# A change to a kernel

A Trainium2 kernel in raw Bass. Each change is traced through the code before it is run; then its result is given, and at the end why.

## The inputs

From the reference program:

~~~python
kernel_name = 'mk_xattn_ffn_d1_seqx_r2_e5b600'
~~~

The reference program's inputs, by name, type and shape:

~~~text
x: float32 [16, 224, 512]
ctx_768: float32 [16, 750, 384]
mask_BxS2_bk0: bool [16, 750]
L0_xattn_W_q: float32 [512, 512]
L0_xattn_W_k: float32 [384, 512]
L0_xattn_W_v: float32 [384, 512]
L0_xattn_W_o: float32 [512, 512]
L0_xattn_b_o: float32 [512]
L0_ffn_Wr: float32 [512, 8]
L0_ffn_W1: float32 [8, 512, 2048]
L0_ffn_W2: float32 [8, 2048, 512]
~~~

## The kernel

This version passes the check below. Parts that the changes do not touch are left out, as marked.

~~~python
from contextlib import ExitStack
import concourse.bass as bass
from concourse import mybir
F32 = mybir.dt.float32
F32R = mybir.dt.float32r
I32 = mybir.dt.int32
U32 = mybir.dt.uint32
U8 = mybir.dt.uint8
ALU = mybir.AluOpType
ACT = mybir.ActivationFunctionType
AX = mybir.AxisListType
B, S, D = 16, 224, 512
SK, DC = 750, 384
H, DH = 8, 64
E, F = 8, 2048
NTOK = B * S
CAP = 1120
R = 112
NT = NTOK // R
KC = 125
KA, KB = 128, 64
NKEY = KA + KB
DCH, CCH = D // 128, DC // 128
# ... lines 24 to 27 left out
NPAIR = B // 2
TP = 4
CAPT = (CAP + 127) // 128
BLK = 3
# ... lines 32 to 35 left out
def f32(ap):
    return ap.bitcast(F32)
# ... lines 38 to 43 left out
def preamble(nc, T, A):
    with ExitStack() as ctx:
# ... lines 46 to 48 left out
        sem = lambda n: ctx.enter_context(nc.semaphore(n))
# ... lines 50 to 53 left out
        def _(sp):
# ... lines 55 to 57 left out
        def _(pool):
            pool.memset(T["ident"][:], 0.0).then_inc(cleared, 1)
# ... lines 60 to 66 left out
        def _(dve):
# ... lines 68 to 80 left out
        def _(pe):
# ... lines 82 to 98 left out
def load_bias(sp, T, A):
    sp.dma_start(T["bias"][:], A["bo"].rearrange("(a n) -> a n", a=1).partition_broadcast(R)).then_inc(T["b_in"], 16)
    sp.dma_start(T["wr"][:], A["wr"].rearrange("(c p) n -> p c n", p=128)).then_inc(T["b_in"], 16)
# ... lines 102 to 105 left out
PARTS = {"wk": (0, CCH), "wq": (CCH, DCH), "wv": (CCH + DCH, CCH), "wo": (2 * CCH + DCH, DCH)}
WCH = 2 * (CCH + DCH)
def chunks_before(name):
    return PARTS[name][0] + PARTS[name][1]
NU = 16
def order(text):
    named = []
    for word in text.split():
        kind = word.rstrip("-0123456789")
# ... lines 115 to 134 stand in the diff
""")
PE_FIRST = order("""
    s0 s1 q1 s2 k1 v0 s3 t0 v1 s4 t1 o0 v2 s5 t2 o1 v3 q2 s6 t3 o2 k2 s7 t4 o3 q3 s8 t5 o4 k3
    s9 t6 fc0 o5 s10 t7 fc1 o6 fx0 s11 t8 o7 fc2 fx1 s12 t9 o8 fx2 s13 t10 o9 fx3 s14 t11 o10 k0 s15 t12 q0 o11
""")
ACT_FIRST = order("""
    s0 w7 s1 w8 q1 w9 s2 k1 v0 t0 s3 v1 t1 s4 o0 w10 v2 t2 s5 o1 w11 v3 q2 t3 s6 o2 w12 k2 t4 s7 o3 w13 q3 t5 s8 o4 k3
    t6 s9 fc0 o5 t7 s10 fc1 o6 fx0 t8 s11 o7 fc2 fx1 t9 s12 o8 fx2 t10 s13 o9 fx3 t11 s14 o10 k0 t12 s15 q0 o11
""")
DVE_FIRST = order("""
    s0 w7 s1 w8 q1 w9 s2 k1 v0 s3 t0 v1 s4 t1 o0 w10 v2 fs0 fs1 s5 t2 o1 w11 v3 fs2 fs3 q2 fa0 s6 t3 o2 w12 k2 s7 t4 o3 w13 q3
    fp0 fp1 s8 t5 o4 k3 fp2 fp3 s9 t6 fc0 o5 s10 t7 fc1 o6 fx0 s11 t8 o7 fc2 fx1 s12 t9 o8 fx2 s13 t10 o9 fx3 s14 t11 o10 k0
    s15 t12 mb0 q0 o11
# ... lines 148 to 157 stand in the diff
        return first
    if nxt is None:
        return end
    return middle if nxt else [x for x in middle if x not in OF_NEXT]
def pe_steps(prev, nxt):
    return steps(prev, nxt, PE_FIRST, PE_STEPS, PE_END)
def act_steps(prev, nxt):
    return steps(prev, nxt, ACT_FIRST, ACT_STEPS, ACT_END)
# ... lines 166 to 168 left out
    return steps(prev, nxt, POOL_FIRST, POOL_STEPS, [])
PRO_ORDER = order("fc0 fc1 fc2 fx0 fx1 fx2 fx3 k0 q0")
SPLIT_AT = {("fx", 0): "wk", ("k", 0): "wq"}
def ring_order(prev, nxt):
# ... lines 173 to 178 stand in the diff
        return NPRO
    if isinstance(p, int) and p == NPAIR:
        return NITER * (NPAIR - 1) + len(ring_order(True, False))
    return NITER * p
def attention_short(nc, T, A):
    with ExitStack() as ctx:
        def sb(name, shape, dt=F32):
            return ctx.enter_context(nc.sbuf_tensor(name, shape, dt))
        def psum(name):
            return ctx.enter_context(nc.psum_tensor(name, [128, 512], F32))
        def sem(name):
            return ctx.enter_context(nc.semaphore(name))
# ... lines 191 to 194 left out
        xT = [sb(f"xT_{k}", [128, DCH, TP * R], F32R) for k in ("hi", "lo")]
        cT = [sb(f"cT_{k}", [128, CCH, TP * 128], F32R) for k in ("hi", "lo")]
        qz = [[sb(f"q{h}_{k}", [128, 2, TP * R], F32R) for k in ("hi", "lo")] for h in range(2)]
# ... lines 198 to 201 left out
        P = sb("probs", [R, 4, 2, 2 * NKEY])
        pT = [sb(f"pT_{k}", [128, 2, 2 * S], F32R) for k in ("hi", "lo")]
        oT = [sb(f"oT_{k}", [128, HP, TP * R], F32R) for k in ("hi", "lo")]
        x2T = sb("x2T", [128, DCH, TP * R])
        w_raw = sb("w_raw", [128, 2, D])
# ... lines 207 to 213 stand in the diff
        psS, psT = [psum("psS0"), psum("psS1")], [psum("psT0"), psum("psT1")]
        psO, psJ = [psum("psO0"), psum("psO1")], [psum("psJ0"), psum("psJ1")]
        m_in, xr_in = sem("m_in"), sem("xr_in")
        x2_out, xn2_out = sem("x2_out"), sem("xn2_out")
        proj_mm, proj_hi, proj_done = sem("proj_mm"), sem("proj_hi"), sem("proj_done")
        s_mm, masked, exped, recip, normed = sem("s_mm"), sem("masked"), sem("exped"), sem("recip"), sem("normed")
        t_mm, pt_hi, pt_lo = sem("t_mm"), sem("pt_hi"), sem("pt_lo")
        o_mm, o_hi, o_lo = sem("o_mm"), sem("o_hi"), sem("o_lo")
        st1_done, var1, eps1, rs1_done, xn_done = sem("st1_done"), sem("var1"), sem("eps1"), sem("rs1_done"), sem("xn_done")
# ... lines 223 to 228 stand in the diff
            v = A["mask"].rearrange("(q b) k -> q b k", b=2)[bass.ds(p, 1)]
            return v[:, b, SK - NKEY:SK].partition_broadcast(R)
        def index(p, prev, nxt, kind, i):
            return (PRO_ORDER if p is None else ring_order(prev, nxt)).index((kind, i))
        def ring(p, prev, nxt, kind, i):
            return index(p, prev, nxt, kind, i) + (0 if p is None else ring_start(p))
        def bank(p, prev, nxt, kind, i):
            first = 0 if p is None or not isinstance(p, int) else ring_start(p)
            return psJ[(first + index(p, prev, nxt, kind, i)) % 2]
# ... lines 238 to 244 stand in the diff
            return src[b * KB:(b + 1) * KB, 0:HP * DH].rearrange("p (a d) -> p a d", d=DH)
        def rest_home(of, i, half):
            h = i - 1
            return of[half * KB:(half + 1) * KB, :, half ^ h, h, :]
        def last_of(p, prev, nxt, *jobs):
            return max(index(p, prev, nxt, *job) for job in jobs) + 1 + ring_start(p)
# ... lines 251 to 268 left out
        def _(sp):
# ... lines 270 to 272 left out
            def load_ahead(p):
                sp.wait_ge(proj_mm, ring_start(p) - 2)
# ... lines 275 to 277 left out
            def rows_out(p, prev, nxt):
                sp.wait_ge(proj_done, ring(p, prev, nxt, "wo", TP - 1) + 1)
# ... lines 280 to 305 left out
        def _(pool):
            def rstd(n, var_sem, mv, rs, e_sem, out_sem, cols):
                pool.wait_ge(var_sem, n)
                nc.gpsimd.tensor_tensor(rs, mv, T["eps"][0:R, 0:cols], ALU.add).then_inc(e_sem, 1)
# ... lines 310 to 315 left out
            def iteration(p, prev, nxt):
                for kind, i in pool_steps(prev, nxt):
# ... lines 318 to 327 left out
                    else:
                        if i == 0:
                            pool.wait_ge(xr_in, 16 * p + 16)
                            if not prev:
                                pool.wait_ge(T["b_in"], 32)
                        nc.gpsimd.tensor_tensor(xr[:, i, :], xr[:, i, :], T["bias"][:], ALU.add).then_inc(biased, 1)
# ... lines 334 to 341 left out
            with pool.Fori(1, NPAIR - 1) as p:
                iteration(p, True, True)
            iteration(NPAIR - 1, True, False)
            for t in range(TP):
                tail_ln(NPAIR, t)
        @block.scalar
        def _(act):
            def split_hi(p, prev, nxt, kind, i):
                act.wait_ge(proj_mm, ring(p, prev, nxt, kind, i) + 1)
# ... lines 351 to 356 stand in the diff
                    nc.scalar.activation(va[0][:, i // 3, :, 0:64], v_half(src, 0), ACT.Copy)
                    nc.scalar.activation(va[0][:, i // 3, :, 128:192], v_half(src, 1), ACT.Copy).then_inc(proj_hi, 1)
                elif kind == "v":
                    nc.scalar.activation(rest_home(vb[0], i, 0), rest_half(src, 0), ACT.Copy)
                    nc.scalar.activation(rest_home(vb[0], i, 1), rest_half(src, 1), ACT.Copy).then_inc(proj_hi, 1)
                elif kind == "q":
                    for h in range(2):
                        nc.scalar.activation(qz[h][0][own[h], i % 2, :], src[own[h], 0:TP * R], ACT.Copy)
                    for h in range(2):
                        a = nc.scalar.activation(qz[h][0][own[1 - h], i % 2, :], src[own[h], 0:TP * R], ACT.Copy)
                    a.then_inc(proj_hi, 1)
                else:
                    nc.scalar.activation(kz[0][own[0], i % 2, :], src[own[0], 0:2 * NKEY], ACT.Copy)
                    for piece in range(2):
                        a = nc.scalar.activation(second_k(kz[1][own[1], i % 2, :], piece), first_k(src[own[1], 0:2 * NKEY], piece), ACT.Copy)
                    a.then_inc(proj_hi, 1)
            def split_weight(c):
                act.wait_ge(w_in[c % NS], 16 * (c // NS + 1))
                nc.scalar.activation(T["w_hi"][:, c, :], ring_slots[c % NS], ACT.Copy).then_inc(w_hi, 1)
            def iteration(p, prev, nxt):
                for kind, i in act_steps(prev, nxt):
                    if kind in SPLIT:
# ... lines 379 to 386 left out
                    elif kind == "t":
                        act.wait_ge(t_mm, NU * p + i + 1)
                        n = turned_cols(i)
                        nc.scalar.activation(pT[0][:, i % 2, 0:n], psT[i % 2][:, 0:n], ACT.Copy).then_inc(pt_hi, 1)
                    elif kind == "o" and i % 2:
                        hp, b, _ = unit(i)
                        act.wait_ge(o_mm, NU // 2 * p + i // 2 + 1)
                        nc.scalar.activation(oT[0][:, hp, b * S:(b + 1) * S], psO[i // 2 % 2][:, 0:S], ACT.Copy).then_inc(o_hi, 1)
                    elif kind == "w":
                        split_weight(i)
            for kind, i in PRO_ORDER:
                if (kind, i) in SPLIT_AT:
                    at, n = PARTS[SPLIT_AT[kind, i]]
                    for c in range(at, at + n):
                        split_weight(c)
                if kind == "q":
# ... lines 403 to 408 stand in the diff
            iteration(NPAIR, True, None)
        @block.vector
        def _(dve):
            def split_lo(p, prev, nxt, kind, i):
                dve.wait_ge(proj_hi, hi_count(p, prev, nxt, kind, i))
# ... lines 414 to 419 stand in the diff
                    nc.vector.tensor_tensor(va[1][:, i // 3, :, 0:64], v_half(src, 0), f32(va[0][:, i // 3, :, 0:64]), ALU.subtract)
                    a, h, o = v_half(src, 1), va[0][:, i // 3, :, 128:192], va[1][:, i // 3, :, 128:192]
                elif kind == "v":
                    nc.vector.tensor_tensor(rest_home(vb[1], i, 0), rest_half(src, 0), f32(rest_home(vb[0], i, 0)), ALU.subtract)
                    a, h, o = rest_half(src, 1), rest_home(vb[0], i, 1), rest_home(vb[1], i, 1)
                elif kind == "q":
                    nc.vector.tensor_tensor(qz[0][1][0:64, i % 2, :], src[0:64, 0:TP * R], f32(qz[0][0][0:64, i % 2, :]), ALU.subtract)
                    a, h, o = src[64:128, 0:TP * R], qz[1][0][64:128, i % 2, :], qz[1][1][64:128, i % 2, :]
                else:
                    nc.vector.tensor_tensor(kz[0][64:128, i % 2, :], src[0:64, 0:2 * NKEY], f32(kz[0][0:64, i % 2, :]), ALU.subtract)
                    moved = [first_k(src[64:128, 0:2 * NKEY], 0), second_k(kz[1][64:128, i % 2, :], 0), second_k(kz[1][0:64, i % 2, :], 0)]
                    nc.vector.tensor_tensor(moved[2], moved[0], f32(moved[1]), ALU.subtract)
                    a, h, o = first_k(src[64:128, 0:2 * NKEY], 1), second_k(kz[1][64:128, i % 2, :], 1), second_k(kz[1][0:64, i % 2, :], 1)
                nc.vector.tensor_tensor(o, a, f32(h), ALU.subtract).then_inc(proj_done, 1)
# ... lines 434 to 451 left out
            def mask_bias(n):
                dve.wait_ge(m_in, 32 * n)
                nc.vector.tensor_scalar(mb[:, :, 0:NKEY], m_sb[:], 1.0, BIG, ALU.subtract, ALU.mult).then_inc(mbias, 1)
                nc.vector.tensor_scalar(mb[:, :, NKEY:], m_sb[:, :, 0:KA], 1.0, BIG, ALU.subtract, ALU.mult).then_inc(mbias, 1)
                dve.wait_ge(mbias, 2 * n)
            def tail_stats(p, prev, nxt, t):
                at = ring(p, prev, nxt, "wo", t) + 1
                dve.wait_ge(proj_mm, at)
                if t == 0:
                    dve.wait_ge(biased, TP * p)
                nc.vector.tensor_tensor(xr[:, t, :], bank(p, prev, nxt, "wo", t)[0:R, :], xr[:, t, :], ALU.add).then_inc(proj_done, 1)
                dve.wait_ge(proj_done, at)
# ... lines 464 to 466 left out
            def tail_apply(p, t):
                dve.wait_ge(rs2_done, TP * p - TP + t + 1)
                nc.vector.tensor_scalar(xn2[:, t, :], xr[:, t, :], mv2[:, t, 0:1], rs2[:, t:t + 1],
                                        ALU.subtract, ALU.mult).then_inc(xn2_done, 1)
            def split_weight(c):
                dve.wait_ge(w_hi, c + 1)
                nc.vector.tensor_tensor(T["w_lo"][:, c, :], ring_slots[c % NS], f32(T["w_hi"][:, c, :]),
                                        ALU.subtract).then_inc(w_lo, 1)
            def iteration(p, prev, nxt):
                for kind, i in dve_steps(prev, nxt):
                    if kind in SPLIT:
                        split_lo(p, prev, nxt, kind, i)
                    elif kind == "s":
                        held(dve, passed, s_mm, NU * p + i + 1)
                        b = (i // 2) % 2
                        for it in range(2):
                            s = nc.vector.tensor_tensor_reduce(
                                out=probs(i)[:, it, :], in0=psS[i % 2][0:R, it * NKEY:(it + 1) * NKEY], in1=mb[:, b, mask_order(half(i))],
                                scale=SCALE, scalar=BIG, op0=ALU.add, op1=ALU.min, accum_out=nmax[:, i % 4, it:it + 1])
                        s.then_inc(masked, 1)
                    elif kind == "t":
                        dve.wait_ge(pt_hi, NU * p + i + 1)
                        n = turned_cols(i)
                        nc.vector.tensor_tensor(pT[1][:, i % 2, 0:n], psT[i % 2][:, 0:n], f32(pT[0][:, i % 2, 0:n]),
                                                ALU.subtract).then_inc(pt_lo, 1)
                    elif kind == "o" and i % 2:
                        hp, b, _ = unit(i)
                        dve.wait_ge(o_hi, NU // 2 * p + i // 2 + 1)
                        nc.vector.tensor_tensor(oT[1][:, hp, b * S:(b + 1) * S], psO[i // 2 % 2][:, 0:S],
                                                f32(oT[0][:, hp, b * S:(b + 1) * S]), ALU.subtract).then_inc(o_lo, 1)
# ... lines 497 to 502 left out
                    elif kind == "mb":
                        held(dve, passed, masked, NU * p + NU)
                        mask_bias(p + 2)
                    elif kind == "wo":
# ... lines 507 to 520 stand in the diff
                        nc.vector.tensor_copy(
                            T["logits"][:, :, bass.ds(p * TP - TP, TP)].rearrange("p e t -> p t e"),
                            src[0:R, TP * R:TP * R + TP * E].rearrange("p (t e) -> p t e", e=E)).then_inc(proj_done, 1)
                    elif kind == "w":
                        split_weight(i)
# ... lines 526 to 528 left out
            for kind, i in PRO_ORDER:
                if (kind, i) == ("fc", 2):
                    for t in range(TP):
                        front_apply(1, t)
                if (kind, i) == ("k", 0):
                    mask_bias(1)
                if (kind, i) in SPLIT_AT:
                    at, n = PARTS[SPLIT_AT[kind, i]]
                    for c in range(at, at + n):
# ... lines 538 to 543 stand in the diff
            iteration(NPAIR, True, None)
        @block.tensor
        def _(pe):
            ident = T["ident"]
            def product(out, stationary, moving, n, first=True, last=True):
                for c in range(n):
                    for j, (a, b) in enumerate(((0, 0), (0, 1), (1, 0))):
                        mm = nc.tensor.matmul(out, stationary(a, c), moving(b, c), start=first and c == 0 and j == 0,
                                              stop=last and c == n - 1 and j == 2, skip_group_check=True)
# ... lines 553 to 557 left out
            def proj(p, prev, nxt, kind, i, n):
                at = ring(p, prev, nxt, kind, i)
                out = bank(p, prev, nxt, kind, i)
                if p is not None or at >= 2:
                    pe.wait_ge(proj_done, at - 1)
# ... lines 563 to 566 left out
                if kind == "fx":
                    pe.wait_ge(xn_done, n)
                    for t in range(TP):
                        mm = nc.tensor.transpose(out[:, t * R:(t + 1) * R], x_sb[:, t, i * 128:(i + 1) * 128], ident[0:R, 0:R])
                elif kind == "fc":
                    pe.wait_ge(c_in, C_LOADS * n)
                    for j in range(TP):
                        mm = nc.tensor.transpose(out[:, j * 128:(j + 1) * 128], c_sb[:, j, i * 128:(i + 1) * 128], ident[:])
# ... lines 575 to 580 left out
                elif kind == "q":
                    if i == 0:
                        pe.wait_ge(proj_done, ring(p, prev, nxt, "fx", DCH - 1) + 1)
                    mm = product(out[:, 0:TP * R], lambda k, c: wq[k][:, c, i * 128:(i + 1) * 128], lambda k, c: xT[k][:, c, :], DCH)
                elif kind == "k":
                    if i == 0:
                        pe.wait_ge(proj_done, ring(p, prev, nxt, "fc", CCH - 1) + 1)
# ... lines 588 to 593 left out
                    mm = product(out[0:R, :], lambda k, c: oT[k][:, c, i * R:(i + 1) * R], lambda k, c: wo[k][:, c, :], HP)
                elif kind == "tt":
                    pe.wait_ge(xn2_done, TP * p - TP + i + 1)
                    for c in range(DCH):
                        mm = nc.tensor.transpose(out[:, c * R:(c + 1) * R], xn2[:, i, c * 128:(c + 1) * 128], ident[0:R, 0:R])
# ... lines 599 to 605 stand in the diff
                    hp, b, h = unit(i)
                    early = not prev and i < 2
                    if kind == "s":
                        if i == 0:
                            pe.wait_ge(proj_done, ring_start(p))
                        elif i % 4 == 0:
                            pe.wait_ge(proj_done, last_of(p, prev, nxt, ("q", hp), ("k", hp)))
                        if not early:
                            pe.wait_ge(masked, NU * p + i - 1)
                        for it in range(2):
                            at = b * S + it * R
                            for k in range(2):
                                mm = nc.tensor.matmul(psS[i % 2][0:R, it * NKEY:(it + 1) * NKEY], qz[h][k][:, hp % 2, at:at + R],
                                                      kz[h][:, hp % 2, b * NKEY:(b + 1) * NKEY], start=k == 0, stop=k == 1,
                                                      skip_group_check=True)
                        mm.then_inc(s_mm, 1)
                    elif kind == "t":
# ... lines 623 to 625 left out
                        for it in range(2):
                            mm = nc.tensor.transpose(psT[i % 2][:, it * R:(it + 1) * R], P[:, i // 2 % 4, it, keys_a(half(i))], ident[0:R, 0:R])
                        if h:
                            for it in range(2):
                                mm = nc.tensor.transpose(psT[i % 2][:, S + it * R:S + (it + 1) * R],
                                                         P[:, i // 2 % 4, it, KA:2 * KA], ident[0:R, 0:R])
                        mm.then_inc(t_mm, 1)
                    elif kind == "o":
                        pe.wait_ge(pt_lo, NU * p + i + 1)
                        if i == 0:
                            pe.wait_ge(proj_done, last_of(p, prev, nxt, ("v", 0)))
                        if i == 1:
                            pe.wait_ge(proj_done, last_of(p, prev, nxt, ("v", 1), ("v", 2)))
                        if i == 2:
                            pe.wait_ge(proj_done, last_of(p, prev, nxt, ("v", 3)))
# ... lines 641 to 643 left out
                        mm = product(out, lambda k, c: va[k][:, b, hp, h * DH:h * DH + 128], lambda k, c: pT[k][:, i % 2, 0:S], 1,
                                     first=h == 0, last=False)
                        if h:
                            mm = product(out, lambda k, c: vb[k][:, hp, b, :, :], lambda k, c: pT[k][:, i % 2, S:2 * S], 1, first=False)
                            mm.then_inc(o_mm, 1)
                    elif kind in RINGED:
                        proj(p, prev, nxt, kind, i, p + 2)
                    elif kind == "lt":
# ... lines 652 to 665 stand in the diff
            iteration(NPAIR, True, None)
GSTEPS = 5 + 2 * H + 2
def general_order():
    out = [("xT", c, 0) for c in range(DCH)] + [("cT", c, 0) for c in range(CCH)] + [("v", j, 0) for j in range(SK // KC)]
    for h in range(H):
# ... lines 671 to 673 left out
    for it in range(2):
        out += [("oT", 0, it), ("wo", 0, it), ("x2T", 0, it), ("lg", 0, it)]
    return out
def attention_general(nc, T, A):
    with ExitStack() as ctx:
        def sb(name, shape, dt=F32):
            return ctx.enter_context(nc.sbuf_tensor(f"g_{name}", shape, dt))
        def sem(name):
            return ctx.enter_context(nc.semaphore(f"g_{name}"))
        NK, HALF = SK // KC, SK // 2
# ... lines 684 to 688 left out
        xT, cT = sb("xT", [128, DCH, 2 * R]), sb("cT", [128, CCH, SK])
        qT, kT, v_sb = sb("qT", [DH, 2 * R]), sb("kT", [DH, SK]), sb("v", [KC, NK, D])
        pT, o_sb, oT, x2T = sb("pT", [KC, NK, R]), sb("o", [R, 2, D]), sb("oT", [128, DCH, R]), sb("x2T", [128, DCH, R])
        nmin, ssum = sb("nmin", [R, 3]), sb("ssum", [R, 2])
        st, mv, rs = sb("st", [R, 2, 6]), sb("mv", [R, 2, 2]), sb("rs", [R, 2])
        ps = [ctx.enter_context(nc.psum_tensor(f"g_ps{i}", [128, 512], F32)) for i in range(2)]
# ... lines 695 to 704 left out
        def _(sp):
# ... lines 706 to 726 left out
        def _(pool):
            def rstd(n, cols, v, r):
                pool.wait_ge(var, n)
                nc.gpsimd.tensor_tensor(r, v, T["eps"][0:R, 0:cols], ALU.add).then_inc(eps, 1)
# ... lines 731 to 737 left out
        def _(act):
# ... lines 739 to 743 left out
        def _(dve):
            dve.sem_inc(taken, 1)
            dve.wait_ge(T["b_in"], 32)
            with dve.Fori(0, B) as b:
# ... lines 748 to 760 left out
                for it in range(2):
                    nc.vector.tensor_scalar(x_sb[:, it, :], x_sb[:, it, :], mv[:, it, 0:1], rs[:, it:it + 1],
                                            ALU.subtract, ALU.mult).then_inc(xn_done, 1)
# ... lines 764 to 766 left out
                for n, (kind, i, it) in enumerate(ORDER):
# ... lines 768 to 771 left out
                    if kind == "xT":
                        last = nc.vector.tensor_copy(xT[:, i, :], ps[0][:, 0:2 * R])
                    elif kind == "cT":
                        nc.vector.tensor_copy(cT[:, i, 0:HALF], ps[0][:, 0:HALF])
                        last = nc.vector.tensor_copy(cT[:, i, HALF:SK], ps[1][:, 0:HALF])
                    elif kind == "v":
                        last = nc.vector.tensor_copy(v_sb[:, i, :], ps[0][0:KC, :])
                    elif kind == "q":
                        last = nc.vector.tensor_copy(qT[:], ps[0][0:DH, 0:2 * R])
                    elif kind == "k":
                        nc.vector.tensor_copy(kT[:, 0:HALF], ps[0][0:DH, 0:HALF])
                        last = nc.vector.tensor_copy(kT[:, HALF:SK], ps[1][0:DH, 0:HALF])
                    elif kind == "s":
# ... lines 785 to 793 left out
                        last = nc.vector.tensor_scalar(P[:], P[:], ssum[:, 1:2], None, ALU.mult)
                    elif kind == "pT":
                        for k in range(2):
                            last = nc.vector.tensor_copy(pT[:, k * NK // 2:(k + 1) * NK // 2, :],
                                                         ps[k][0:KC, 0:NK // 2 * R].rearrange("p (c r) -> p c r", r=R))
                    elif kind == "o":
                        last = nc.vector.tensor_copy(o_sb[:, it, i * DH:(i + 1) * DH], ps[0][0:R, 0:DH])
                    elif kind == "oT":
                        last = nc.vector.tensor_copy(oT[:], ps[0][:, 0:DCH * R].rearrange("p (c r) -> p c r", r=R))
                    elif kind == "wo":
                        nc.vector.tensor_tensor(xr[:, it, :], ps[0][0:R, :], xr[:, it, :], ALU.add).then_inc(x2_done, 1)
# ... lines 805 to 808 left out
                        nc.vector.tensor_scalar(xn2[:, it, :], xr[:, it, :], mv[:, it, 0:1], rs[:, it:it + 1],
                                                ALU.subtract, ALU.mult).then_inc(xn2_done, 1)
                    elif kind == "x2T":
                        last = nc.vector.tensor_copy(x2T[:], ps[0][:, 0:DCH * R].rearrange("p (c r) -> p c r", r=R))
                    else:
                        last = nc.vector.tensor_copy(T["logits"][:, :, bass.ds(2 * b + it, 1)].rearrange("p e o -> p (e o)"),
                                                     ps[0][0:R, 0:E])
                    if kind != "wo":
                        last.then_inc(taken, 1)
                assert done[0] == GSTEPS
        @block.tensor
        def _(pe):
            ident = T["ident"]
# ... lines 822 to 826 left out
            pe.wait_ge(T["b_in"], 32)
            with pe.Fori(0, B) as b:
                for n, (kind, i, it) in enumerate(ORDER):
                    pe.wait_ge(taken, 1 + TAKEN * b + sum(k != "wo" for k, _, _ in ORDER[:n]))
# ... lines 831 to 893 left out
def split_pair_hi(act, nc, T, e, pair, j):
    act.wait_ge(T["w_in"][pair % 2], 32 * (WPAIRS // 2 * e + pair // 2 + 1))
    nc.scalar.activation(piece(T, 0, pair, j), staged(T, pair, j), ACT.Copy).then_inc(T["w_hi_done"], 1)
def split_pair_lo(engine, T, e, pair, j):
    engine.wait_ge(T["w_hi_done"], PIECES * (WPAIRS * e + pair) + j + 1)
    engine.tensor_tensor(piece(T, 1, pair, j), staged(T, pair, j), f32(piece(T, 0, pair, j)), ALU.subtract).then_inc(T["w_lo_done"], 1)
def select(dve, nc, T, W, then):
    rank, red, eq, sel = W["rank"], W["red"], W["eq"], W["sel"]
    src = T["logits"]
# ... lines 903 to 912 left out
def gates(dve, nc, T, then, shifted, exped):
    z, red = T["z"], T["gate_red"]
    then(nc.vector.tensor_reduce(red[:, 0, :], over_experts(T["logits"][:]), AX.X, ALU.max))
    nc.vector.tensor_tensor(z, T["logits"][:], each_expert(red[:, 0, :]), ALU.subtract).then_inc(shifted, 1)
# ... lines 917 to 924 left out
def ranks_before(dve, nc, T, then, marks):
    before = T["before"]
    then(nc.vector.tensor_tensor_scan(flat(before[:]), flat(T["not_first"][:]), flat(T["keep"][:]), 0.0, ALU.mult, ALU.add))
    nc.vector.tensor_tensor(before[:], before[:], T["keep"][:], ALU.subtract).then_inc(marks, 1)
# ... lines 929 to 931 left out
    nc.tensor.matmul(pos, T["after"][:], flat(T["keep"][:]), start=True, stop=False)
    nc.tensor.matmul(pos, T["ones_m"][:], flat(T["before"][:]), start=False, stop=True).then_inc(placed, 1)
def router(nc, T, A):
    with ExitStack() as ctx:
        def sb(name, shape, dt=F32):
            return ctx.enter_context(nc.sbuf_tensor(name, shape, dt))
        def sem(name):
            return ctx.enter_context(nc.semaphore(name))
# ... lines 940 to 947 left out
        ps = ctx.enter_context(nc.psum_tensor("count_ps", [128, 512], F32))
# ... lines 949 to 952 left out
        def _(sp):
# ... lines 954 to 957 left out
        def _(pool):
# ... lines 959 to 977 left out
        def _(dve):
# ... lines 979 to 987 left out
            nc.vector.tensor_reduce(cnt[:], T["has"][:], AX.X, ALU.add).then_inc(counts, 1)
# ... lines 989 to 995 left out
            dve.wait_ge(tables, 2 + sum(len(when) for when in WHEN))
# ... lines 997 to 1013 left out
        def _(act):
# ... lines 1015 to 1018 left out
        def _(pe):
# ... lines 1020 to 1024 left out
def threshold(nc, T):
    with ExitStack() as ctx:
        def sb(name, shape, dt=F32):
            return ctx.enter_context(nc.sbuf_tensor(name, shape, dt))
        def sem(name):
            return ctx.enter_context(nc.semaphore(name))
        low, cand, bit, add_i = sb("low", [R, E], I32), sb("cand", [R, E], I32), sb("bit", [R, E], I32), sb("add_i", [R, E], I32)
        take, cnt, quota = sb("take", [R, E]), sb("tcnt", [R, E]), sb("quota", [R, E])
        ge, above, tie, before = sb("ge", [R, E, NT]), sb("above", [R, E, NT]), sb("tie", [R, E, NT]), sb("before_t", [R, E, NT])
        ps = ctx.enter_context(nc.psum_tensor("th_ps", [128, 512], F32))
# ... lines 1035 to 1040 left out
        def _(dve):
# ... lines 1042 to 1052 left out
            with dve.Fori(0, BITS) as i:
# ... lines 1054 to 1057 left out
                nc.vector.tensor_reduce(cnt[:], ge[:], AX.X, ALU.add).then_inc(part, 1)
# ... lines 1059 to 1069 left out
            nc.vector.tensor_reduce(cnt[:], above[:], AX.X, ALU.add).then_inc(part, 1)
# ... lines 1071 to 1073 left out
            nc.vector.tensor_tensor(before[:], before[:], tie[:], ALU.subtract).then_inc(part, 1)
# ... lines 1075 to 1081 left out
        def _(pe):
# ... lines 1083 to 1086 left out
            nc.tensor.matmul(ps[0:R, 0:E * NT], T["after"][:], flat(tie[:]), start=True, stop=False)
# ... lines 1088 to 1090 left out
        def _(pool):
            pool.wait_ge(placed, 1)
        @block.scalar
        def _(act):
# ... lines 1095 to 1097 left out
        def _(sp):
# ... lines 1099 to 1116 left out
def experts(nc, T, A):
    with ExitStack() as ctx:
        def sb(name, shape, dt=F32):
            return ctx.enter_context(nc.sbuf_tensor(name, shape, dt))
        def psum(name):
            return ctx.enter_context(nc.psum_tensor(name, [128, 512], F32))
        def sem(name):
            return ctx.enter_context(nc.semaphore(name))
        w1, w2 = T["w1"], T["w2"]
        xg, ys = T["xg"], T["ys"]
        xT = [[sb(f"xgT{i}_{k}", [128, DCH, BLK * 128], F32R) for k in ("hi", "lo")] for i in range(2)]
# ... lines 1128 to 1164 left out
        def _(sp):
# ... lines 1166 to 1171 left out
        def _(pool):
            def gather(n):
# ... lines 1174 to 1176 left out
                if n:
                    pool.wait_ge(x_mm, DCH * n)
# ... lines 1179 to 1183 left out
            def scatter(n):
                e, k = divmod(n, NBLK)
                for t in range(BLK):
# ... lines 1187 to 1190 left out
                    nc.gpsimd.indirect_dma_start(
                        out=A["out"], out_offset=bass.IndirectOffsetOnAxis(ap=sid[e % 2][0:m, c:c + 1].bitcast(U32), axis=0),
                        in_=ys[0:m, t, :], in_offset=None, compute_op=ALU.add).then_inc(scattered, 16)
                    if shared:
                        pool.wait_ge(scattered, scatters(n) + 16 * BLK)
                        nc.gpsimd.indirect_dma_start(
                            out=A["out"], out_offset=bass.IndirectOffsetOnAxis(ap=sid[e % 2][0:PART, CAPT:CAPT + 1].bitcast(U32), axis=0),
                            in_=ys[PART:2 * PART, t, :], in_offset=None, compute_op=ALU.add).then_inc(scattered, 16)
# ... lines 1199 to 1205 left out
        def _(act):
            def split_x(n, c):
                m = cols(n % NBLK)
                act.wait_ge(x_mm, DCH * n + c + 1)
                nc.scalar.activation(xT[n % 2][0][:, c, 0:m], psX[c % 2][:, 0:m], ACT.Copy).then_inc(x_hi, 1)
# ... lines 1211 to 1231 left out
        def _(dve):
            def split_x(n, c):
                m = cols(n % NBLK)
                dve.wait_ge(x_hi, DCH * n + c + 1)
                nc.vector.tensor_tensor(xT[n % 2][1][:, c, 0:m], psX[c % 2][:, 0:m], f32(xT[n % 2][0][:, c, 0:m]),
                                        ALU.subtract).then_inc(x_lo, 1)
# ... lines 1238 to 1372 left out
        def _(pe):
# ... lines 1374 to 1379 left out
            def turn(n, c):
# ... lines 1381 to 1383 left out
                if DCH * n + c >= 2:
                    pe.wait_ge(x_lo, DCH * n + c - 1)
# ... lines 1386 to 1388 left out
                    mm = nc.tensor.transpose(psX[c % 2][:, at:at + m], xg[0:m, t, c * 128:(c + 1) * 128], T["ident"][0:m, 0:m])
                    at += m
                mm.then_inc(x_mm, 1)
            def hidden(n, f, full):
                e, k = divmod(n, NBLK)
                m = cols(k) if full else 256 + PART * (k == SHARED)
                if f == 0:
                    pe.wait_ge(x_lo, DCH * (n + 1))
# ... lines 1397 to 1400 left out
                product(psH[f % 2][:, 0:m], lambda a, c: w1[a][:, c, f * 128:(f + 1) * 128], lambda b, c: xT[n % 2][b][:, c, 0:m],
                        range(DCH), True, True).then_inc(h_mm, 1)
# ... lines 1403 to 1434 left out
            def slot_turn(e):
                pe.wait_ge(cols_copied, e + 1)
                nc.tensor.transpose(psI[:, 128:128 + CAPT * 4], slot_cols[:], T["ident"][0:CAPT * 4, 0:CAPT * 4]).then_inc(slots_turned, 1)
# ... lines 1438 to 1472 left out
    sb = lambda name, shape, dt=F32: ctx.enter_context(nc.sbuf_tensor(name, shape, dt))
    return {
        "ident": sb("ident", [128, 128]), "ones": sb("ones", [128, 1]), "mhalf": sb("mhalf", [128, TP]), "eps": sb("eps", [128, TP]),
# ... lines 1476 to 1478 left out
def routing(nc, ctx):
    sb = lambda name, shape, dt=F32: ctx.enter_context(nc.sbuf_tensor(name, shape, dt))
    xg, ys = sb("xg", [128, BLK, D]), sb("ys", [128, BLK, D])
    table = lambda of, i: of[0:R, i // 2, i % 2 * E * NT:(i % 2 + 1) * E * NT].rearrange("p (e t) -> p e t", e=E)
    return {
# ... lines 1484 to 1492 left out
        "psI": ctx.enter_context(nc.psum_tensor("psI", [128, 512], F32)),
# ... lines 1494 to 1502 left out
def build(nc, x, ctx, mask, wq, wk, wv, wo, bo, wr, w1, w2, out):
# ... lines 1504 to 1506 left out
    with ExitStack() as stack:
        T = persistent(nc, stack)
        T["dump_cleared"] = stack.enter_context(nc.semaphore("dump_cleared"))
        with ExitStack() as att:
# ... lines 1511 to 1515 left out
            T["x_in"], T["c_in"], T["b_in"] = (att.enter_context(nc.semaphore(n)) for n in ("x_in", "c_in", "b_in"))
# ... lines 1517 to 1546 left out
~~~

## The check

Each version is built for the chip and then run in the instruction-level simulator with its race detector on. The run must end, and the outputs must be finite and agree with the reference within bounds. A version can fail by a data race, a semaphore race, a deadlock, NaN or inf, wrong values, a read of memory that it has not written, or a refusal by the build. The simulator fills memory that was never written with NaN and refuses most reads of bytes that still belong to an earlier tile. The race detector takes semaphore waits and drains, with what follows from them, as order. Queue order serves between TensorE's matmuls and transposes, except in the row-tile case below; on another engine it does not order a compute instruction's write after an earlier compute instruction's read, whatever the distance. It also counts as data races, when nothing orders them, two engines on one PSUM bank and 32-partition quadrant, reads included; two matmuls from different row tiles of one tiling mode into one bank and quadrant; and two Pool instructions in which different Q7 cores both read or both write the same 16 partitions, the cores being counted from each operand's start partition. A wait on an engine's compute instruction covers its earlier compute instructions. Most reads of SBUF or PSUM bytes last written under another tensor's name are refused, padding included.

## Change 1, to the kernel above

~~~diff
--- before.py
+++ after.py
@@ -115,20 +115,20 @@
         named.append((kind, int(word[len(kind):])))
     return named
 PE_STEPS = order("""
-    t-3 q1 s0 k1 o-4 t-2 o-3 s1 s2 t-1 v0 s3 q2 o-2 o-1 t0 wo0 wo1 s4 v1 wo2 t1 v2 o0 v3 s5 o1 tt0 t2 t3
-    s6 s7 tt1 wo3 o2 t4 k2 o3 q3 t5 s8 k3 o4 t6 s9 s10 fc0 o5 tt2 t7 s11 tt3 fx0 o6 fx1 t8
-    s12 lg0 o7 fx2 t9 lt0 s13 o8 fc1 t10 fc2 o9 t11 s14 fx3 s15 k0 q0 o10 o11 t12
+    t-3 q1 s0 k1 o-4 t-2 o-3 s1 s2 t-1 v0 s3 q2 o-2 o-1 t0 wo0 wo1 s4 v1 wo2 t1 v2 o0 v3 s5 o1 t2 t3
+    s6 s7 wo3 o2 t4 k2 o3 q3 t5 s8 tt0 k3 o4 tt1 t6 s9 s10 fc0 o5 tt2 t7 s11 tt3 o6 t8 lg0
+    s12 fx0 o7 t9 lt0 fx1 s13 fx2 o8 fc1 t10 fc2 o9 t11 s14 fx3 s15 k0 q0 o10 o11 t12
 """)
 ACT_STEPS = order("""
     o-4 t-3 q1 k1 t-2 o-3 s0 v0 t-1 o-2 q2 o-1 s1 t0 s2 v1 s3 o0 v2 t1 v3 o1 t2 s4 s5 t3 s6 o2 t4 k2 o3
-    s7 q3 t5 k3 s8 o4 fc0 t6 o5 t7 s9 fx0 fx1 t8 s10 s11 fx2 t9 o6 s12 fc1 fc2 o7 t10 t11 fx3 o8 o9
+    s7 q3 t5 tt0 k3 s8 o4 tt1 t6 fc0 o5 tt2 t7 s9 tt3 t8 s10 s11 fx0 t9 o6 fx1 s12 fx2 fc1 fc2 o7 t10 t11 fx3 o8 o9
     s13 k0 o10 s14 q0 o11 t12 s15
 """)
 DVE_STEPS = order("""
     s0 t-3 o-4 q1 s1 k1 t-2 fs0 fs1 t-1 o-3 v0 o-2 fs2 fs3 q2 o-1 s2 wo0 fa0 wo1 t0 s3 o0 v1
-    s4 wo2 fp0 ap0 ap1 t1 v2 s5 v3 tt0 ap2 o1 t2 fp1 tt1 o2 fp2 s6 t3 wo3 t4 s7 k2 fp3 o3
-    s8 ap3 o4 q3 t5 k3 s9 fc0 tt2 t6 tt3 s10 fx0 s11 t7 s12 fx1 o5 o6 lg0 t8 lt0 fx2 t9
-    s13 fc1 fc2 t10 o7 fx3 s14 o8 s15 t11 o9 k0 mb0 o10 q0 t12 o11
+    s4 wo2 fp0 ap0 ap1 t1 v2 s5 v3 ap2 o1 t2 fp1 o2 fp2 s6 t3 wo3 t4 s7 k2 fp3 o3
+    s8 ap3 o4 q3 t5 tt0 k3 s9 tt1 t6 fc0 s10 tt2 s11 t7 tt3 s12 o5 o6 lg0 t8 lt0 fx0 fx1 t9
+    s13 fx2 fc1 fc2 t10 o7 fx3 s14 o8 s15 t11 o9 k0 mb0 o10 q0 t12 o11
 """)
 POOL_STEPS = order("""
     u0 fl0 u1 tl0 tl1 u2 u3 tl2 u4 u5 u6 tl3 u7 u8 u9 u10 u11 bi0 bi1 u12 u13 u14 bi2 bi3 u15
@@ -148,10 +148,10 @@
 """)
 POOL_FIRST = order("u0 u1 u2 u3 u4 u5 fl0 u6 u7 u8 u9 u10 u11 bi0 u12 bi1 u13 bi2 u14 bi3 u15")
 PE_END = order("t-3 o-4 t-2 o-3 wo0 t-1 o-2 wo1 o-1 wo2 tt0 wo3 tt1 tt2 tt3 lg0 lt0")
-ACT_END = order("t-3 o-4 t-2 o-3 t-1 o-2 o-1")
+ACT_END = order("t-3 o-4 t-2 o-3 t-1 o-2 o-1 tt0 tt1 tt2 tt3")
 DVE_END = order("t-3 o-4 t-2 o-3 wo0 t-1 o-2 wo1 o-1 ap0 wo2 ap1 tt0 wo3 ap2 tt1 ap3 tt2 tt3 lg0 lt0")
 RINGED = ("q", "k", "v", "fx", "fc", "wo", "tt", "lg")
-SPLIT = ("fx", "fc", "v", "q", "k")
+SPLIT = ("fx", "fc", "v", "q", "k", "tt")
 OF_NEXT = order("fx0 fx1 fx2 fx3 fc0 fc1 fc2 q0 k0 fs0 fs1 fs2 fs3 fa0 fp0 fp1 fp2 fp3 mb0 fl0")
 def steps(prev, nxt, first, middle, end):
     if not prev:
@@ -173,6 +173,7 @@
     return [x for x in pe_steps(prev, nxt) if x[0] in RINGED]
 NPRO, NITER, NFIRST = len(PRO_ORDER), len(ring_order(True, True)), len(ring_order(False, True))
 HITER = sum(k in SPLIT for k, _ in ring_order(True, True))
+HFIRST = sum(k in SPLIT for k, _ in ring_order(False, True))
 assert (NPRO + NFIRST) == NITER and NITER % 2 == 0
 def ring_start(p):
     if isinstance(p, int) and p == 0:
@@ -207,7 +208,7 @@
         idle = x2T[:].rearrange("p c r -> p (c r)")
         ring_slots = [w_raw[:, 0, :], w_raw[:, 1, :]] + [idle[:, i * D:(i + 1) * D] for i in range(DCH * TP * R // D)]
         NS = len(ring_slots)
-        lgT = sb("lgT", [E, TP * R])
+        lgT, wr_parts, add_parts = sb("lgT", [2 * E, TP * R]), sb("wr_parts", [128, DCH, 2, E], F32R), sb("add_parts", [2 * E, E])
         nmax, ssum, rsum = sb("nmax", [R, 4, 2]), sb("ssum", [R, 4, 2]), sb("rsum", [R, 4, 2])
         st1, mv1, rs1 = sb("st1", [R, TP, 6]), sb("mv1", [R, TP, 2]), sb("rs1", [R, TP])
         st2, mv2, rs2 = sb("st2", [R, TP, 6]), sb("mv2", [R, TP, 2]), sb("rs2", [R, TP])
@@ -223,6 +224,7 @@
         st2_done, var2, eps2, rs2_done, xn2_done = sem("st2_done"), sem("var2"), sem("eps2"), sem("rs2_done"), sem("xn2_done")
         biased, lg_copied, lg_t, mbias, zeros = sem("biased"), sem("lg_copied"), sem("lg_t"), sem("mbias"), sem("zeros")
         passed = sem("passed")
+        wr_hi, wr_done, add_done = sem("wr_hi"), sem("wr_done"), sem("add_done")
         w_in, w_hi, w_lo = [sem(f"w_in{i}") for i in range(NS)], sem("w_hi_done"), sem("w_lo_done")
         rows = lambda ap, p, t=TP: ap.rearrange("(q t r) d -> q r t d", t=t, r=R)[bass.ds(p, 1)].rearrange("o r t d -> (o r) t d")
         def m_row(p, b):
@@ -238,7 +240,11 @@
         def hi_count(p, prev, nxt, kind, i):
             if p is None:
                 return PRO_ORDER.index((kind, i)) + 1
-            return [x for x in ring_order(prev, nxt) if x[0] in SPLIT].index((kind, i)) + 1 + NPRO + HITER * p
+            at = [x for x in ring_order(prev, nxt) if x[0] in SPLIT].index((kind, i)) + 1 + NPRO
+            if not prev:
+                return at
+            last = len([x for x in OF_NEXT if x[0] in SPLIT]) if isinstance(p, int) and p == NPAIR else 0
+            return at + HFIRST - HITER - last + HITER * p
         def v_half(src, h):
             return src[:, 0:D].rearrange("p (a h d) -> p a h d", h=2, d=DH)[:, :, h, :]
         def rest_half(src, b):
@@ -351,6 +357,9 @@
                 src = bank(p, prev, nxt, kind, i)
                 if kind == "fx":
                     nc.scalar.activation(xT[0][:, i, :], src[:, 0:TP * R], ACT.Copy).then_inc(proj_hi, 1)
+                elif kind == "tt":
+                    nc.scalar.activation(xT[0][:, :, i * R:(i + 1) * R], src[:, 0:DCH * R].rearrange("p (c r) -> p c r", c=DCH),
+                                         ACT.Copy).then_inc(proj_hi, 1)
                 elif kind == "fc":
                     nc.scalar.activation(cT[0][:, i, :], src[:, 0:TP * 128], ACT.Copy).then_inc(proj_hi, 1)
                 elif kind == "v" and i in (0, 3):
@@ -403,6 +412,8 @@
                     act.wait_ge(zeros, 6)
                 split_hi(None, False, True, kind, i)
             iteration(0, False, True)
+            act.wait_ge(T["b_in"], 32)
+            nc.scalar.activation(wr_parts[:, :, 0, :], T["wr"][:], ACT.Copy).then_inc(wr_hi, 1)
             with act.Fori(1, NPAIR - 1) as p:
                 iteration(p, True, True)
             iteration(NPAIR - 1, True, False)
@@ -414,6 +425,9 @@
                 src = bank(p, prev, nxt, kind, i)
                 if kind == "fx":
                     a, h, o = src[:, 0:TP * R], xT[0][:, i, :], xT[1][:, i, :]
+                elif kind == "tt":
+                    a, h, o = (src[:, 0:DCH * R].rearrange("p (c r) -> p c r", c=DCH), xT[0][:, :, i * R:(i + 1) * R],
+                               xT[1][:, :, i * R:(i + 1) * R])
                 elif kind == "fc":
                     a, h, o = src[:, 0:TP * 128], cT[0][:, i, :], cT[1][:, i, :]
                 elif kind == "v" and i in (0, 3):
@@ -507,14 +521,10 @@
                         tail_stats(p, prev, nxt, i)
                     elif kind == "ap":
                         tail_apply(p, i)
-                    elif kind == "tt":
-                        dve.wait_ge(proj_mm, ring(p, prev, nxt, "tt", i) + 1)
-                        src = bank(p, prev, nxt, "tt", i)[:, 0:DCH * R].rearrange("p (c r) -> p c r", c=DCH)
-                        nc.vector.tensor_copy(x2T[:, :, i * R:(i + 1) * R], src).then_inc(proj_done, 1)
                     elif kind == "lg":
                         dve.wait_ge(proj_mm, ring(p, prev, nxt, "lg", 0) + 1)
                         src = bank(p, prev, nxt, "lg", 0)
-                        nc.vector.tensor_copy(lgT[:], src[0:E, 0:TP * R]).then_inc(lg_copied, 1)
+                        nc.vector.tensor_copy(lgT[:], src[0:2 * E, 0:TP * R]).then_inc(lg_copied, 1)
                     elif kind == "lt":
                         dve.wait_ge(lg_t, p)
                         src = bank(p, prev, nxt, "lg", 0)
@@ -538,6 +548,9 @@
                         split_weight(c)
                 split_lo(None, False, True, kind, i)
             iteration(0, False, True)
+            dve.wait_ge(wr_hi, 1)
+            nc.vector.tensor_tensor(wr_parts[:, :, 1, :], T["wr"][:], f32(wr_parts[:, :, 0, :]), ALU.subtract).then_inc(wr_done, 1)
+            nc.vector.tensor_tensor(add_parts[:], T["ident"][0:2 * E, 0:E], T["ident"][0:2 * E, E:2 * E], ALU.add).then_inc(add_done, 1)
             with dve.Fori(1, NPAIR - 1) as p:
                 iteration(p, True, True)
             iteration(NPAIR - 1, True, False)
@@ -599,7 +612,9 @@
                 else:
                     pe.wait_ge(proj_done, ring(p, prev, nxt, "tt", TP - 1) + 1)
                     for c in range(DCH):
-                        mm = nc.tensor.matmul(out[0:E, 0:TP * R], T["wr"][:, c, :], x2T[:, c, :], start=c == 0, stop=c == DCH - 1)
+                        for k in range(2):
+                            mm = nc.tensor.matmul(out[0:2 * E, 0:TP * R], wr_parts[:, c].rearrange("p k e -> p (k e)"), xT[k][:, c, :],
+                                                  start=c == 0 and k == 0, stop=c == DCH - 1 and k == 1, skip_group_check=True)
                 mm.then_inc(proj_mm, 1)
             def iteration(p, prev, nxt):
                 for kind, i in pe_steps(prev, nxt):
@@ -652,14 +667,16 @@
                         out = bank(p, prev, nxt, "lg", 0)
                         held(pe, passed, lg_copied, p)
                         for t in range(TP):
-                            mm = nc.tensor.transpose(out[0:R, TP * R + t * E:TP * R + (t + 1) * E], lgT[:, t * R:(t + 1) * R], ident[0:E, 0:E])
+                            mm = nc.tensor.matmul(out[0:R, TP * R + t * E:TP * R + (t + 1) * E], lgT[:, t * R:(t + 1) * R], add_parts[:],
+                                                  start=True, stop=True, skip_group_check=True)
                         mm.then_inc(lg_t, 1)
             for kind, i in PRO_ORDER:
                 if kind == "q":
                     pe.wait_ge(zeros, 6)
                 proj(None, False, True, kind, i, 1)
             iteration(0, False, True)
-            pe.wait_ge(T["b_in"], 32)
+            pe.wait_ge(wr_done, 1)
+            pe.wait_ge(add_done, 1)
             with pe.Fori(1, NPAIR - 1) as p:
                 iteration(p, True, True)
             iteration(NPAIR - 1, True, False)
~~~

### Trace

1. The diff, in order.
 - PE_STEPS, ACT_STEPS, DVE_STEPS: `tt0..tt3` and `fx0..fx3` move; ACT gains `tt` steps.
 - ACT_END gains `tt0 tt1 tt2 tt3`; `SPLIT` gains `"tt"`.
 - `HFIRST` is new; `hi_count` is rewritten (semaphore `proj_hi`).
 - `lgT` grows to [16, 448]; `wr_parts` [128, 4, 2, 8] F32R and `add_parts` [16, 8] are new; semaphores `wr_hi`, `wr_done`, `add_done` are new.
 - ACT and DVE get a `tt` branch writing `xT[0]` and `xT[1]`; DVE's copy into `x2T` goes.
 - ACT and DVE build `wr_parts`, DVE builds `add_parts`, after iteration 0.
 - PE's `lg` uses `wr_parts` and `xT`; `lt` becomes a matmul with `add_parts`; the PE wait on `b_in` goes.

2. Ring order first, since banks and `proj_done` follow PE's list. New PE_STEPS, ringed only: q1 k1 v0 q2 wo0 wo1 v1 wo2 v2 v3 wo3 k2 q3 tt0 k3 tt1 fc0 tt2 tt3 lg0 fx0 fx1 fx2 fc1 fc2 fx3 k0 q0. That is 28 entries, indices 0 to 27. The first iteration has q1 k1 v0 v1 v2 q2 v3 k2 q3 fc0 fc1 fx0 k3 and so on: q1 k1 v0 v1 v2 v3 q2 k2 q3 k3 fc0 fc1 fx0 fc2 fx1 fx2 fx3 k0 q0, 19 entries. NPRO is 9, so 9 + 19 = 28 and the assert holds.

3. Do ACT and DVE serve the ring in the same order? ACT_STEPS split entries: q1 k1 v0 q2 v1 v2 v3 k2 q3 tt0 k3 tt1 fc0 tt2 tt3 fx0 fx1 fx2 fc1 fc2 fx3 k0 q0. PE without wo and lg: q1 k1 v0 q2 v1 v2 v3 k2 q3 tt0 k3 tt1 fc0 tt2 tt3 fx0 fx1 fx2 fc1 fc2 fx3 k0 q0. Same, 23 entries. DVE: q1 k1 v0 q2 wo0 wo1 v1 wo2 v2 v3 wo3 k2 q3 tt0 k3 tt1 fc0 tt2 tt3 lg0 lt0 fx0 fx1 fx2 fc1 fc2 fx3 k0 q0. Same with wo and lg in place. `proj_done` therefore rises in ring order.

4. Does `hi_count` match increments of `proj_hi`? Prologue gives 9. Iteration 0 adds HFIRST = 19 (every ringed kind there is in SPLIT), total 28. For p = 1 the first entry must be 29. The formula gives at = 1 + 9 = 10, plus HFIRST 19, minus HITER 23, plus 23·1, which is 29. For p = 2: 52, and 28 + 23 + 1 = 52. For iteration 7 (`prev=True, nxt=False`) the list drops OF_NEXT's nine split entries (fx 4, fc 3, q0, k0), leaving 14. First entry: 10 − 4 + 161 = 167; after p = 6 the total is 28 + 138 = 166. At p = 8 (NPAIR) the total is 166 + 14 = 180, so tt0 must be 181. Formula: 10 + 19 − 23 − 9 + 184 = 181. Every count closes. ACT_END's four `tt` match DVE_END's four and PE_END's four.

5. `ring_start(NPAIR)` is NITER·7 + len(ring_order(True, False)) = 196 + 19 = 215, unrelated to SPLIT; bank parity is computed from it on every engine alike.

6. Is `xT` safe to be reused? Previously fx wrote xT and q0..q3 read it. Now tt writes xT columns and lg reads it, between the last q and the next fx. The last q reader is q3 (index 12). tt0 is index 13. ACT's `tt0` waits `proj_mm >= ring(tt0)+1`; `proj_mm` is incremented by q3's last matmul earlier, and a wait on an engine's compute instruction covers its earlier compute instructions. The WAR of ACT on xT[0] against q3 closes, and DVE's xT[1] write follows via `proj_hi`. k3 reads `cT`, not xT.

7. Then lg at index 19 reads xT; fx0 at index 20 overwrites it. PE runs lg0 then fx0, and ACT waits fx0's `proj_mm`, after lg's. So lg's reads are complete. DVE likewise through `proj_hi`. In xT[1], fx writes follow tt writes on DVE; two writes to xT[0] on ACT (tt0..tt3 then fx0) are separated by ACT's wait on fx0's `proj_mm`, and PE's lg waited on `proj_done` of tt3, which DVE incremented after ACT's `proj_hi`. That chain orders them.

8. q0 must see the fx data: PE waits `proj_done >= fx3 + 1`, index 25 before q0 at 27. Does q1 of the next iteration still read fx's xT? tt comes only after q3, yes. In DVE_STEPS tt follows q3 too.

9. lg waits on `proj_done` at ring(tt3)+1 and, as a ring job, `proj_done >= at − 1`. With bank parity, lg uses index 19, tt3 index 18. DVE's `lg0` copies to lgT, incrementing `lg_copied`; `lt0` then increments `proj_done`. In ring terms fx0 (index 20) needs `proj_done >= start+19`, that is tt3; fx1 (21) needs lg, that is DVE's `lt0`. PE has lt0 before fx1: "lg0 s12 fx0 o7 t9 lt0 fx1". DVE order: "s12 o5 o6 lg0 t8 lt0 fx0". Is there a deadlock?

10. Walk the tight stretch. PE: t5 s8 tt0 k3 o4 tt1 t6 s9 s10 fc0 o5 tt2 t7 s11 tt3 o6 t8 lg0 s12 fx0 o7 t9 lt0 fx1 s13. ACT: q3 t5 tt0 k3 s8 o4 tt1 t6 fc0 o5 tt2 t7 s9 tt3 t8 s10 s11 fx0 t9 o6. DVE: q3 t5 tt0 k3 s9 tt1 t6 fc0 s10 tt2 s11 t7 tt3 s12 o5.
 - DVE s12 sits before o5, o6, lg0. PE s12 needs `masked` 16p + 11, s0 to s10, done by then. Before it, PE o6 writes the psO bank of pair 3, and t8 and lg0 come first. lg0 needs tt3 done and ring index 17 (tt2); DVE reaches tt3 before s12.
 - PE o6 may wait on an earlier psO buffer: o6, o7 use psO[1], last used by o2, o3, copied at DVE's o3. Only odd `o` acts on ACT and DVE, so DVE's o5 is free of o6.
 - PE t8 writes psT[0], last read by DVE t6, done. t8 needs probabilities of half 8, which ACT's s8 precedes and u8 on Pool follows.

11. ACT side: at tt3 ACT waits PE's tt3, behind PE's s11 and t7. PE s11 needs masked of s9: DVE s9 precedes tt1. PE t7 needs u7. ACT t8 waits PE t8. PE t8 needs Pool's u8, from ACT's s8, done. ACT s10, s11 need DVE's s10, s11. ACT fx0 needs PE fx0, behind lg0 and s12; both depend only on items already met. ACT t9 needs PE t9, behind o7; u9 comes from ACT s9, earlier. PE o7 needs `pt_lo` for t7: DVE t7 precedes tt3. PE lt0 needs DVE lg0, which waits PE lg0; DVE o5 and o6 before it need ACT's o5, earlier. DVE t8 needs ACT t8. DVE lt0 needs PE lt0. No cycle. DVE fx0 and fx1 need ACT's: fx1 follows ACT o6 (a no-op), PE fx1 needs lt0's `proj_done`. Then DVE t9 needs ACT t9, earlier. PE s13 needs masked s11; DVE done. PE o8 etc. unchanged in pattern: DVE o7 follows t10; PE o10 uses psO[1] after o7.

12. Does tt get its input? PE tt waits `xn2_done` from DVE's ap, which all precede `o4` in DVE: ap0 ap1 ap2, ap3. PE_END: ap3 precedes tt2 in DVE, while DVE's tt0 and tt1 need ACT_END's tt0 and tt1, after o-1. PE_END has wo3 between tt0 and tt1, consistent. The ring wait for wo3 asks wo2; fine.

13. `x2T` use: its `idle` bytes are `ring_slots` for weights in iteration 0. No reader of x2T remains, so nothing stale there.

14. `wr_parts`: ACT writes [128, 4, 8] strided after `b_in >= 32`; DVE writes half 1 after `wr_hi`, itself reading `T["wr"]` covered by the same wait. PE waits `wr_done >= 1`, which implies ACT's part. Pool waits `b_in` in its iteration 1 already. The PE operand `wr_parts[:, c].rearrange("p k e -> p (k e)")` is 16 contiguous columns of F32R, and xT is F32R: dtypes agree. Output partitions 0 to 15, 448 columns, one bank.

15. `add_parts`: identity rows 0..15, columns 0..7 plus 8..15, so row j and row 8+j give column j. DVE reads ident; had DVE been ordered after Pool's ident build? Ident's build is done in `preamble`, whose block precedes attention. `lt`: lgT[16, 112]ᵀ @ add_parts[16, 8] gives [112, 8], the sum over hi and lo weights. With k both xT parts, the sum is (hi+lo)(hi+lo), full product. Stationary and moving are both F32.

16. `lt` with `start=True` four times in lg's bank: first_mm clears bits over the bank, not data; nothing accumulates after. Columns 448 to 480 fit 512. The bank is shared with lg rows, which DVE copied before `lg_copied`. The copy reads [0:16], and PE writes after `held(pe, passed, lg_copied, p)`.

17. lgT rewrite WAR: DVE lg0 of the next p writes lgT, after its own wait on `lg_t` in `lt0`. Closed. Space: lgT's columns are unchanged (rows are free); wr_parts 256 bytes plus add_parts 32 bytes per partition. Small growth; the total cannot be formed.

18. ACT's `tt` write is a 3-D strided [128, 4, 112] output in SBUF read from PSUM; DVE reads the same PSUM bank only after `proj_hi`. PE refills that bank two ring jobs later on `proj_done`. Bank conflicts close.

19. Precision: the split removes only rounding at the lo·lo level, so routing should hold. `fc0` in PE before tt2: cT's last reader is k3 at index 14 and v3, before fc0 at 16; closed.

20. Weighing: the riskiest new access is reuse of `xT` by tt between q3 and fx0, closed by `act.wait_ge(proj_mm, ring(p, prev, nxt, kind, i) + 1)`. No fault was found on the printed lines; the remaining risk lies in lines left out. The forecast is a pass.

Verdict before the run: it passes the check (chance of passing: 80 in 100).

### Result

The version passed the check.

## Why change 1 passed

A near version failed with a data race:

~~~text
PsumBankConflict: PSUM bank conflict (core 0): DVE READ(psJ1) and the earlier PE WRITE(psJ1) both use PSUM bank 7, partitions 0-31, and nothing orders them: the earlier instruction is PE instruction #687 and engine DVE is only synchronized with PE instructions through #683.
Prior Instruction I-4617 :  PE Matmult out=[dt.float32@psJ1_set+336:[[512, 128], [1, 112]]] in=[dt.float32@ident_set:[[128, 112], [1, 112]], dt.float32@x_sb_set+1664:[[2048, 112], [1, 128]]] start_tensor_calc=True stop_tensor_calc=True is_transpose=True tile_size=(128, 128) tile_position=(0, 0)  update:S[proj_mm]++1
[cut]
~~~

From that version to this one:

~~~diff
--- before.py
+++ after.py
@@ -128,5 +128,5 @@
     s0 t-3 o-4 q1 s1 k1 t-2 fs0 fs1 t-1 o-3 v0 o-2 fs2 fs3 q2 o-1 s2 wo0 fa0 wo1 t0 s3 o0 v1
     s4 wo2 fp0 ap0 ap1 t1 v2 s5 v3 ap2 o1 t2 fp1 o2 fp2 s6 t3 wo3 t4 s7 k2 fp3 o3
-    s8 ap3 o4 q3 t5 tt0 k3 s9 tt1 t6 fc0 s10 tt2 s11 t7 tt3 s12 o5 o6 lg0 t8 fx0 lt0 fx1 t9
+    s8 ap3 o4 q3 t5 tt0 k3 s9 tt1 t6 fc0 s10 tt2 s11 t7 tt3 s12 o5 o6 lg0 t8 lt0 fx0 fx1 t9
     s13 fx2 fc1 fc2 t10 o7 fx3 s14 o8 s15 t11 o9 k0 mb0 o10 q0 t12 o11
 """)
~~~

The fragile place is the bank of `lg0`. In the ring, `lg0` has index 19 and `fx1` index 21, so both use `psJ1`. In `proj`, `pe.wait_ge(proj_done, at - 1)` makes `fx1` wait for 20 completions past the ring start. That count protects the bank only if the 20th increment belongs to `lg0`. Its increment is the DVE copy into `T["logits"]` in the `lt` branch, which reads `psJ1`.

The DVE line "o6 lg0 t8 lt0 fx0 fx1" keeps this right: `lt0` is 20th and `fx0` 21st, matching PE's ring.

The near version had "t8 fx0 lt0 fx1". There `fx0` supplies the 20th increment, so PE may start `fx1` before `lt0` has read. The message fits: the PE write is a transpose from `x_sb_set+1664`, which is 3·512 + 128, so `t` = 3 and `i` = 1, `fx1`; its output offset 336 is 3·112 in `psJ1`. The DVE read is likely the `lt0` copy, though the part of the message shown does not print that instruction.

The rule comes from the code: a counting semaphore names no job, so DVE must complete jobs in ring order. The message and the PSUM page supply the bank × quadrant conflict.

On a chip. No chip run of this version is shown, and a pass in the simulator leaves that open.

The trace in hindsight. The forecast was right. Steps 3 and 9 decided it: ring-order increments, and `fx1` waiting for `lg`; step 20 ranked `xT` reuse higher instead.

False: step 1 says that `fx0..fx3` move, but `fx3` keeps its place in all three lists. Also false: step 2's "v2 q2 v3 k2 q3 fc0" is really v2 v3 q2 k2 q3 k3 fc0, as it then gives. Step 13, "No reader of x2T remains": `split_weight` still reads it through `ring_slots`. Step 14, "in its iteration 1 already": `if not prev` means p = 0. Step 19, "removes only rounding at the lo·lo level": `lg` forms all four products, lo·lo included.

Steps 10, 11 and 16 rested partly on left-out waits and `held`; the pass settles those doubts for the checker, as well as space and accuracy.

To carry over. When step lists on several engines share one counting semaphore, check that the consuming engine's increments, including one delayed to a later step such as `lt0`, fall in the order that the producer's bank waits assume.
